# Spreading the attention layer's per-block VectorE epilogue over four steps of the software pipeline

A Trainium2 kernel in raw Bass, reviewed for correctness before it was run.

## The reference

~~~python
import numpy as np
import jax
import jax.numpy as jnp
def _softmax(x, axis=-1):
    return jax.nn.softmax(x, axis=axis)
def _gelu(x):
    return jax.nn.gelu(x, approximate=True)
def _silu(x):
    return jax.nn.silu(x)
def _sigmoid(x):
    return jax.nn.sigmoid(x)
def _layernorm(x, axis=-1, eps=1e-5):
    m = jnp.mean(x, axis=axis, keepdims=True)
    v = jnp.var(x, axis=axis, keepdims=True)
    return (x - m) / jnp.sqrt(v + eps)
def _scatter_add(tgt, idx, src, axis=0):
    return tgt.at[idx].add(src)
def _segment_sum(src, seg, n):
    return jax.ops.segment_sum(src, seg, n)
kernel_name = 'mk_adj_resnorm_d2_adj_256_1b742d'
def setup_inputs(seed: int = 0):
    np.random.seed(seed)
    _w = jnp.asarray
    def _rec_inputs():
        import jax
        import jax.numpy as jnp
        _gk = jax.random.key(seed)
        x = -0.0005207 + 1.001 * jax.random.normal(jax.random.fold_in(_gk, 1), (8192, 256), jnp.float32)
        _a = jax.random.bernoulli(jax.random.fold_in(_gk, 2), 0.00390625, (8192, 8192))
        _af = _a.astype(jnp.float32)
        _af = _af * jax.random.uniform(jax.random.fold_in(_gk, 3), (8192, 8192), jnp.float32, 0.05, 0.999999)
        adj = _af
        return x, adj
    x, adj = _rec_inputs()
    def _L0_gnn_setup():
        import jax, jax.numpy as jnp
        import numpy as np
        N = 8192
        D = 256
        DENSITY = 0.02
        key = jax.random.key(seed)
        k1, k2, k3, k4 = jax.random.split(key, 4)
        inputs = jax.random.normal(k1, (N, D), dtype=jnp.float32)
        vals = jax.random.uniform(k2, (N, N), dtype=jnp.float32, minval=0.1, maxval=1.0)
        mask = jax.random.uniform(k3, (N, N), dtype=jnp.float32) < DENSITY
        adj = jnp.where(mask, vals, 0.0)
        H_v = 0.1 * jax.random.normal(k4, (D, 1), dtype=jnp.float32)
        return {'inputs': inputs, 'adj': adj, 'H_v': H_v}
    _L0_gnn_all = _L0_gnn_setup()
    _L0_gnn_in = {k: v for k, v in _L0_gnn_all.items() if k in ('H_v', )}
    del _L0_gnn_all
    def _L1_gnn_setup():
        import jax, jax.numpy as jnp
        import numpy as np
        N = 8192
        D_IN = 256
        D_OUT = 256
        key = jax.random.key(seed)
        k1, k2, k3 = jax.random.split(key, 3)
        x = jax.random.normal(k1, (N, D_IN), dtype=jnp.float32)
        adj = jax.random.uniform(k2, (N, N), dtype=jnp.float32)
        W = jax.random.normal(k3, (D_OUT, D_IN), dtype=jnp.float32) * (1.0 / np.sqrt(D_IN))
        return {'x': x, 'adj': adj, 'W': W}
    _L1_gnn_all = _L1_gnn_setup()
    _L1_gnn_in = {k: v for k, v in _L1_gnn_all.items() if k in ('W', )}
    del _L1_gnn_all
    return {
        "x": x,
        "adj": adj,
        "L0_gnn_H_v": _L0_gnn_in["H_v"],
        "L1_gnn_W": _L1_gnn_in["W"],
    }
def reference(x, adj, L0_gnn_H_v, L1_gnn_W):
    import jax
    import jax.numpy as jnp
    def _L0_gnn_ref(inputs, adj, H_v):
        import jax, jax.numpy as jnp
        import numpy as np
        N = 8192
        D = 256
        DENSITY = 0.02
        scores = jnp.squeeze(inputs @ H_v, -1)
        mask = adj != 0.0
        logits = adj * scores[None, :]
        neg = jnp.asarray(jnp.finfo(logits.dtype).min, logits.dtype)
        logits = jnp.where(mask, logits, neg)
        m = jnp.max(logits, axis=1, keepdims=True)
        e = jnp.where(mask, jnp.exp(logits - m), 0.0)
        s = jnp.sum(e, axis=1, keepdims=True)
        weights = e / jnp.where(s > 0, s, 1.0)
        return weights @ inputs
    def _L1_gnn_ref(x, adj, W):
        import jax, jax.numpy as jnp
        import numpy as np
        N = 8192
        D_IN = 256
        D_OUT = 256
        A_hat = adj + jnp.eye(adj.shape[0], dtype=adj.dtype)
        d_inv_sqrt = jnp.sum(A_hat, axis=1) ** (-0.5)
        A_norm = d_inv_sqrt[:, None] * A_hat * d_inv_sqrt[None, :]
        support = x @ W.T
        out = A_norm @ support
        return jax.nn.relu(out)
    x = _layernorm(x + _L0_gnn_ref(x, adj, L0_gnn_H_v), axis=-1)
    x = _layernorm(x + _L1_gnn_ref(x, adj, L1_gnn_W), axis=-1)
    return x
_drawn_inputs = setup_inputs
def setup_inputs(seed=0):
    import zlib
    import numpy as np
    out = dict(_drawn_inputs(seed))
    spreads = {}
    factors = {}
    for name, (base, spread) in spreads.items():
        noise = np.random.default_rng([zlib.crc32(name.encode()), seed]).standard_normal(out[name].shape)
        drawn = base * np.exp(spread * noise) if base else spread * noise
        out[name] = jnp.asarray(drawn.astype(out[name].dtype))
    for name, factor in factors.items():
        out[name] = (out[name] * factor).astype(out[name].dtype)
    return out
~~~

## The kernel before

This version passed the check below.

Parts that the change does not touch are left out, as marked.

~~~python
from contextlib import ExitStack
import math
import concourse.bass as bass
from concourse import mybir
ALU = mybir.AluOpType
ACT = mybir.ActivationFunctionType
F32 = mybir.dt.float32
F16 = mybir.dt.float16
BF16 = mybir.dt.bfloat16
I32 = mybir.dt.int32
AX_X = mybir.AxisListType.X
P = 128
N = 8192
D = 256
NB = N // P
GROUP = 1024
TILES = GROUP // P
STEPS = N // GROUP
LOAD = 2048
LOADS = N // LOAD
SLOTS = 3
RING = 4
QUARTERS = 4
QUARTER = NB // QUARTERS
EPS = 1e-5
MASKED = -(2.0 ** 100)
EXP_SHIFT = 15.0 * math.log(2.0)
EARLY = 2
X_TOP = 2.0 ** 14
ROW = D + 4
def value(r, off):
    return SLOTS * r + off
def ahead(off, t, k, steps):
    more, k = divmod(k + steps, STEPS)
    return off + more, does(t, more), k
def does(t, lag):
    return t is None or 0 <= t + lag < NB
def graph_network(nc, x, adj, h_v, w, out):
    scores_row = nc.dram_tensor("scores_row", (NB, P), F32).ap()
    y_rows = nc.dram_tensor("y_rows", (N, ROW), F32).ap()
    x1_rows = nc.dram_tensor("x1_rows", (N, ROW), F32).ap()
    with ExitStack() as ctx:
        ident = ctx.enter_context(nc.sbuf_tensor("ident", [P, P], F32))
        least_sum = ctx.enter_context(nc.sbuf_tensor("least_sum", [P, 1], F32))
        attention_layer(nc, x, adj, h_v, scores_row, y_rows, ident, least_sum)
        convolution_layer(nc, adj, w, y_rows, x1_rows, out, ident, least_sum)
def attention_layer(nc, x, adj, h_v, scores_row, y_rows, ident, least_sum):
    MARK_AHEAD, SUM_AHEAD, SCALE_AHEAD, MASK_AHEAD = 18, 17, 16, 15
    EXP_AHEAD, PARTS_AHEAD, DMA_AHEAD, PE_AHEAD = 6, 4, 3, 2
    MARKS = 3
    HIGH_BY_DVE = [7]
    LOW_BY_DVE = [3, 7]
    with ExitStack() as ctx:
        def sb(name, shape, dt):
            return ctx.enter_context(nc.sbuf_tensor(name, shape, dt))
        def sem(name):
            return ctx.enter_context(nc.semaphore(name))
        x_parts = sb("x_parts", [P, NB, 2, D], F16)
        scores = sb("scores", [P, N], F32)
        logits = sb("logits", [P, SLOTS, N], F32)
        absent = sb("absent", [P, MARKS, GROUP], BF16)
        high = sb("high", [P, 2, GROUP], F16)
        wT_hi = sb("wT_hi", [P, RING, GROUP], F16)
        wT_lo = sb("wT_lo", [P, RING, GROUP], F16)
        y = sb("y", [P, SLOTS, ROW], F32)
        step_max = sb("step_max", [P, SLOTS, STEPS], F32)
        step_exp_sum = sb("step_exp_sum", [P, SLOTS, STEPS], F32)
        step_adj_sum = sb("step_adj_sum", [P, SLOTS, STEPS], F32)
        row_max = sb("row_max", [P, SLOTS], F32)
        exp_bias = sb("exp_bias", [P, SLOTS], F32)
        present = sb("present", [P, SLOTS], F32)
        adj_sum = sb("adj_sum", [P, SLOTS], F32)
        exp_sum = sb("exp_sum", [P, SLOTS], F32)
        exp_inv = sb("exp_inv", [P, SLOTS], F32)
        factor = sb("factor", [P, SLOTS], F32)
        carrier = sb("carrier", [P, STEPS], F32)
        stats = sb("stats", [P, 6], F32)
        mean_var = sb("mean_var", [P, 2], F32)
        x_all = logits[:, 1:3, :].rearrange("p a (t d) -> p (a t) d", d=D)
        early = wT_lo[:, :, :].rearrange("p a j -> p (a j)").bitcast(F32)
        h_row = early[:, 0:D]
        score_cols = early[:, D:D + NB]
        score_rows = early[0:NB, 2 * D:2 * D + P]
        ones = early[0:1, 3 * D:3 * D + P]
        squares = sb("squares", [P, QUARTERS], F32)
        top = sb("top", [P, 1], F32)
        small = sb("small", [1, 8], F32)
        gains = sb("gains", [P, 2], F32)
        turned = [ctx.enter_context(nc.psum_tensor(f"turned{i}", [P, GROUP], F32)) for i in range(2)]
        acc = [ctx.enter_context(nc.psum_tensor(f"acc{i}", [P, 2 * D], F32)) for i in range(SLOTS)]
        scores_turned, top_turned, spread = acc[1], acc[2][:, 0:P], acc[2][:, P:P + 2]
        h_in = sem("h_in")
        x_in = [sem(f"x_in{i}") for i in range(QUARTERS)]
        ident_zero = sem("ident_zero")
        ident_ready = sem("ident_ready")
        scored = sem("scored")
        scores_turn = sem("scores_turn")
        score_rows_ready = sem("score_rows_ready")
        scores_out = sem("scores_out")
        scores_in = [sem(f"scores_in{i}") for i in range(LOADS)]
        squared = sem("squared")
        topped = sem("topped")
        top_turn = sem("top_turn")
        bound_ready = sem("bound_ready")
        rooted = sem("rooted_bound")
        chain = sem("prepare_chain")
        gain_pair = sem("gain_pair")
        gain_spread = sem("gain_spread")
        gains_ready = sem("gains_ready")
        x_high = sem("x_high")
        x_low = sem("x_low")
        loaded = [sem(f"loaded{i}") for i in range(SLOTS * LOADS)]
        x_loaded = [sem(f"x_loaded{i}") for i in range(SLOTS)]
        marked = sem("marked")
        adj_summed = sem("adj_summed")
        scaled = sem("scaled")
        masked = sem("masked")
        max_found = sem("max_found")
        bias_ready = sem("bias_ready")
        exp_done = sem("exp_done")
        high_by_act = sem("high_by_act")
        high_by_dve = sem("high_by_dve")
        low_by_pool = sem("low_by_pool")
        low_by_dve = sem("low_by_dve")
        dma_turned = [sem(f"dma_turned{i}") for i in range(RING)]
        carried = sem("carried")
        pe_turned = sem("pe_turned")
        hi_ready = sem("hi_ready")
        lo_ready = sem("lo_ready")
        multiplied = sem("multiplied")
        least_started = sem("least_started")
        tail = sem("tail")
        slots_free = sem("slots_free")
        y_ready = sem("y_ready")
        y_stored = sem("y_stored")
        y_free = sem("y_free")
        TAIL_STEPS = 7
        PAIRS = STEPS // 2
        HIGH_BY_ACT = [k for k in range(1, STEPS, 2) if k not in HIGH_BY_DVE]
        LOW_BY_POOL = [k for k in range(1, STEPS, 2) if k not in LOW_BY_DVE]
        def periods(eng, period):
            for t in (-3, -2, -1, 0):
                period(0, t, t)
            with eng.Fori(0, 20) as r:
                for off in (1, 2, 3):
                    period(r, off, None)
            for t in (61, 62, 63, 64):
                period(0, t, t)
        def static_below(r, g, n):
            return isinstance(r, int) and g < n
        def await_dma_turned(eng, r, off, k):
            eng.wait_ge(dma_turned[k % RING], 32 * (2 * value(r, off) + k // RING + 1))
        def mark_place(off, k):
            return (off * STEPS + k) % MARKS
        def low_place(off, k):
            return logits[:, off % SLOTS, k * GROUP:k * GROUP + GROUP // 2].bitcast(F16)
        def await_part(eng, by_dve, dve_steps, by_other, other_steps, r, off, k):
            ready, steps = (by_dve, dve_steps) if k in dve_steps else (by_other, other_steps)
            eng.wait_ge(ready, len(steps) * value(r, off) + steps.index(k) + 1)
        def make_high(eng, r, off, k):
            n = PAIRS * value(r, off) + k // 2
            if not static_below(r, n, 2):
                await_dma_turned(eng, r, off + (k - 4) // STEPS, (k - 4) % STEPS)
            eng.wait_ge(exp_done, STEPS * value(r, off) + k + 1)
            return (high[:, k // 2 % 2, :], logits[:, off % SLOTS, k * GROUP:(k + 1) * GROUP])
        def subtract_high(eng, r, off, k):
            await_part(eng, high_by_dve, HIGH_BY_DVE, high_by_act, HIGH_BY_ACT, r, off, k)
            return eng.tensor_tensor(low_place(off, k),
                                     logits[:, off % SLOTS, k * GROUP:(k + 1) * GROUP],
                                     high[:, k // 2 % 2, :], ALU.subtract)
        block = ctx.enter_context(nc.Block())
        @block.sync
        def _(sp):
            sp.sem_inc(y_free, SLOTS)
            def load(r, off, c):
                sp.dma_start(logits[:, off % SLOTS, c * LOAD:(c + 1) * LOAD],
# ... lines 177 to 199 left out
            def store(r, off):
                sp.wait_ge(y_ready, value(r, off) + 1)
                sp.sem_inc(carried, 1)
                sp.dma_start(y_rows[bass.ds(value(r, off) * P, P), :],
                             y[:, off % SLOTS, :]).then_inc(y_stored, 16)
            def turn(r, off, k):
                await_part(sp, low_by_dve, LOW_BY_DVE, low_by_pool, LOW_BY_POOL, r, off, k)
                sp.sem_inc(carried, 1)
                g = STEPS * value(r, off) + k
                if not static_below(r, g, RING):
                    sp.wait_ge(multiplied, g - RING + 1)
                    sp.sem_inc(carried, 1)
                for to, of in ((wT_hi, high[:, k // 2 % 2, :]), (wT_lo, low_place(off, k))):
                    sp.dma_start_transpose(to[:, k % RING, :].rearrange("p (t i) -> p t i", i=P), of
                                           ).then_inc(dma_turned[k % RING], 16)
            def period(r, off, t):
                if t == -3:
                    prepare()
                for k in range(STEPS):
                    o, there, kk = ahead(off, t, k, DMA_AHEAD)
                    if there and kk % 2 == 1:
                        turn(r, o, kk)
                    if k == 1 and does(t, 0):
                        sp.wait_ge(y_free, value(r, off) + 1)
                        sp.sem_inc(carried, 1)
                        sp.dma_start(y[:, off % SLOTS, 0:D], x[bass.ds(value(r, off) * P, P), :]
                                     ).then_inc(x_loaded[off % SLOTS], 16)
                    if k % 2 == 0 and does(t, 0) and does(t, SLOTS):
                        sp.wait_ge(pe_turned, PAIRS * value(r, off) + k // 2 + 1)
                        sp.sem_inc(carried, 1)
                        await_dma_turned(sp, r, off, k + 1)
                        sp.sem_inc(carried, 1)
                        sp.wait_ge(adj_summed, STEPS * value(r, off) + k + SUM_AHEAD + 1)
                        sp.sem_inc(carried, 1)
                        load(r, off + SLOTS, k // 2)
                    if k == 7 and does(t, -1):
                        store(r, off - 1)
                if does(t, -1):
# ... lines 238 to 241 left out
        def _(pool):
# ... lines 243 to 246 left out
            def period(r, off, t):
                for k in range(STEPS):
                    o, there, _ = ahead(off, t, k, SCALE_AHEAD)
                    if there:
# ... lines 251 to 255 left out
                        pool.tensor_tensor(part, part, scores[:, k * GROUP:(k + 1) * GROUP],
                                           ALU.mult).then_inc(scaled, 1)
                    o, there, kk = ahead(off, t, k, PARTS_AHEAD)
                    if there and kk in LOW_BY_POOL:
# ... lines 260 to 262 left out
        def _(act):
# ... lines 264 to 290 left out
            def exponentiate(r, off, k):
                u = off % SLOTS
                part = logits[:, u, k * GROUP:(k + 1) * GROUP]
                if k == 0:
                    act.wait_ge(bias_ready, value(r, off) + 1)
                    act.wait_ge(slots_free, value(r, off) + 1)
                act.activation(part, part, ACT.Exp, bias=exp_bias[:, u:u + 1],
                               accum_out=step_exp_sum[:, u, k:k + 1]).then_inc(exp_done, 1)
            def high_from_psum(r, off, k):
                g = STEPS * value(r, off) + k
                act.wait_ge(pe_turned, PAIRS * value(r, off) + k // 2 + 1)
                if not static_below(r, g, RING):
                    act.wait_ge(multiplied, g - RING + 1)
                act.activation(wT_hi[:, k % RING, :], turned[k // 2 % 2][:, :],
                               ACT.Copy).then_inc(hi_ready, 1)
# ... lines 306 to 324 left out
        def _(dve):
            dve.sem_inc(slots_free, SLOTS)
            dve.memset(least_sum[:, :], 3.0e38).then_inc(least_started, 1)
            dve.memset(ones, 1.0)
            links = [0]
            def then(ins):
                links[0] += 1
                ins.then_inc(chain, 1)
                dve.wait_ge(chain, links[0])
            dve.wait_ge(h_in, 16)
            for t in range(NB):
# ... lines 336 to 339 left out
                dve.tensor_tensor_reduce(high[:, t % 2, 0:D], x_all[:, t, :], h_row, 1.0, 0.0,
                                         ALU.mult, ALU.add, score_cols[:, t:t + 1]
                                         ).then_inc(scored, 1)
            dve.wait_ge(squared, QUARTERS)
            dve.tensor_reduce(top[:, :], squares[:, :], AX_X, ALU.max).then_inc(topped, 1)
            dve.wait_ge(scores_turn, 1)
            dve.tensor_copy(score_rows, scores_turned[0:NB, 0:P]).then_inc(score_rows_ready, 1)
            dve.wait_ge(top_turn, 1)
            then(dve.tensor_reduce(small[:, 0:1], top_turned[0:1, :], AX_X, ALU.max))
            dve.tensor_scalar(small[:, 1:2], small[:, 0:1], 2.0 ** -100, None, ALU.max
                              ).then_inc(bound_ready, 1)
            dve.wait_ge(rooted, 1)
            then(dve.tensor_scalar(small[:, 3:4].bitcast(I32), small[:, 2:3].bitcast(I32),
                                   0x7F800000, None, ALU.bitwise_and))
            then(dve.reciprocal(small[:, 4:5], small[:, 3:4]))
            dve.tensor_scalar(small[:, 7:8], small[:, 3:4], 1.0 / X_TOP, None, ALU.mult)
            dve.tensor_scalar(small[:, 6:7], small[:, 4:5], X_TOP, None, ALU.mult
                              ).then_inc(gain_pair, 1)
            dve.wait_ge(gain_spread, 1)
            dve.tensor_copy(gains[:, :], spread).then_inc(gains_ready, 1)
            dve.wait_ge(gains_ready, 1)
            def x_low_part(q):
                dve.wait_ge(x_high, q + 1)
                rows = slice(q * QUARTER, (q + 1) * QUARTER)
                dve.scalar_tensor_tensor(out=x_parts[:, rows, 1, :], in0=x_all[:, rows, :],
                                         scalar=gains[:, 0:1], in1=x_parts[:, rows, 0, :],
                                         op0=ALU.mult, op1=ALU.subtract).then_inc(x_low, 1)
            def mark(r, off, k):
                u, g = off % SLOTS, STEPS * value(r, off) + k
                if k % 2 == 0:
                    dve.wait_ge(loaded[u * LOADS + k // 2], 16 * (r + off // SLOTS + 1))
                if not static_below(r, g, MARKS):
                    dve.wait_ge(masked, g - MARKS + 1)
                dve.tensor_scalar(absent[:, mark_place(off, k), :], logits[:, u, k * GROUP:(k + 1) * GROUP],
                                  0.0, MASKED, ALU.is_equal, ALU.mult).then_inc(marked, 1)
            def mask(r, off, k):
                u, g = off % SLOTS, STEPS * value(r, off) + k
                part = logits[:, u, k * GROUP:(k + 1) * GROUP]
                dve.wait_ge(marked, g + 1)
                dve.wait_ge(scaled, g + 1)
                dve.memset(carrier[:, k:k + 1], 0.0)
                dve.tensor_tensor_reduce(part, part, absent[:, mark_place(off, k), :], 1.0, 2 * MASKED,
                                         ALU.add, ALU.max,
                                         step_max[:, u, k:k + 1]).then_inc(masked, 1)
            def finish_max(r, off):
                u, b = off % SLOTS, value(r, off)
                dve.wait_ge(masked, STEPS * b + STEPS)
                dve.tensor_reduce(row_max[:, u:u + 1], step_max[:, u, :], AX_X,
                                  ALU.max).then_inc(max_found, 1)
                dve.wait_ge(adj_summed, STEPS * b + STEPS)
                dve.tensor_reduce(adj_sum[:, u:u + 1], step_adj_sum[:, u, :], AX_X, ALU.add)
                dve.wait_ge(max_found, b + 1)
                dve.tensor_scalar(present[:, u:u + 1], row_max[:, u:u + 1], MASKED / 2,
                                  gains[:, 1:2], ALU.is_gt, ALU.mult)
                dve.tensor_scalar(exp_bias[:, u:u + 1], row_max[:, u:u + 1], -1.0, EXP_SHIFT,
                                  ALU.mult, ALU.add).then_inc(bias_ready, 1)
            def low_from_psum(r, off, k):
                dve.wait_ge(hi_ready, PAIRS * value(r, off) + k // 2 + 1)
                dve.tensor_tensor(wT_lo[:, k % RING, :], turned[k // 2 % 2][:, :],
                                  wT_hi[:, k % RING, :], ALU.subtract).then_inc(lo_ready, 1)
            def finish_block(r, off):
                u, b = off % SLOTS, value(r, off)
                def follows(ins, n):
                    ins.then_inc(tail, 1)
                    dve.wait_ge(tail, TAIL_STEPS * b + n)
                dve.wait_ge(exp_done, STEPS * b + STEPS)
                dve.wait_ge(bias_ready, b + 1)
                follows(dve.tensor_reduce(exp_sum[:, u:u + 1], step_exp_sum[:, u, :], AX_X,
                                          ALU.add), 1)
                follows(dve.reciprocal(exp_inv[:, u:u + 1], exp_sum[:, u:u + 1]), 2)
                dve.wait_ge(x_loaded[u], 16 * (r + off // SLOTS + 1))
                dve.tensor_scalar(y[:, u, D:D + 1], adj_sum[:, u:u + 1], 1.0, None, ALU.add)
                dve.tensor_tensor(least_sum[:, :], least_sum[:, :], adj_sum[:, u:u + 1], ALU.min)
                follows(dve.tensor_tensor(factor[:, u:u + 1], exp_inv[:, u:u + 1],
                                          present[:, u:u + 1], ALU.mult), 3)
                dve.wait_ge(multiplied, STEPS * b + STEPS)
                follows(dve.scalar_tensor_tensor(out=y[:, u, 0:D], in0=acc[u][:, D:2 * D],
                                                 scalar=factor[:, u:u + 1], in1=y[:, u, 0:D],
                                                 op0=ALU.mult, op1=ALU.add), 4)
                follows(dve.scalar_tensor_tensor(out=y[:, u, 0:D], in0=acc[u][:, 0:D],
                                                 scalar=factor[:, u:u + 1], in1=y[:, u, 0:D],
                                                 op0=ALU.mult, op1=ALU.add), 5)
                follows(dve.bn_stats(stats[:, :], y[:, u, 0:D]), 6)
                dve.memset(y[:, u, D + 3:D + 4], 0.0)
                follows(dve.bn_aggr(mean_var[:, :], stats[:, :]), 7)
                dve.tensor_scalar(y[:, u, D + 1:D + 2], mean_var[:, 1:2], EPS, None, ALU.add)
                dve.tensor_copy(y[:, u, D + 2:D + 3], mean_var[:, 0:1]).then_inc(y_ready, 1)
                dve.sem_inc(slots_free, 1)
            def period(r, off, t):
                for k in range(STEPS):
                    o, there, kk = ahead(off, t, k, MASK_AHEAD)
                    if there:
                        mask(r, o, kk)
                        if kk == STEPS - 1:
                            finish_max(r, o)
                    o, there, kk = ahead(off, t, k, MARK_AHEAD)
                    if there:
                        mark(r, o, kk)
                    if t == -2 and k % 2 == 1:
                        x_low_part(k // 2)
                    o, there, kk = ahead(off, t, k, PE_AHEAD)
                    if there and kk % 2 == 0:
                        low_from_psum(r, o, kk)
                    o, there, kk = ahead(off, t, k, PARTS_AHEAD)
                    if there and kk in HIGH_BY_DVE:
                        to, of = make_high(dve, r, o, kk)
                        dve.tensor_copy(to, of).then_inc(high_by_dve, 1)
                    if there and kk in LOW_BY_DVE:
                        subtract_high(dve, r, o, kk).then_inc(low_by_dve, 1)
                    if k == 4 and does(t, -1):
                        finish_block(r, off - 1)
            periods(dve, period)
        @block.tensor
        def _(pe):
            pe.wait_ge(ident_ready, 1)
            pe.wait_ge(scored, NB)
            pe.transpose(scores_turned[0:NB, 0:P], score_cols, ident[:, :]
                         ).then_inc(scores_turn, 1)
            pe.wait_ge(topped, 1)
            pe.transpose(top_turned[0:1, :], top[:, 0:1], ident[:, :]).then_inc(top_turn, 1)
            pe.wait_ge(gain_pair, 1)
            pe.matmul(spread, ones, small[:, 6:8], start=True, stop=True
                      ).then_inc(gain_spread, 1)
            def turn(r, off, k):
                m = PAIRS * value(r, off) + k // 2
                pe.wait_ge(exp_done, STEPS * value(r, off) + k + 1)
                if not static_below(r, m, 2):
                    pe.wait_ge(lo_ready, m - 1)
                for i in range(TILES):
                    at = k * GROUP + i * P
                    mm = pe.transpose(turned[k // 2 % 2][:, i * P:(i + 1) * P],
                                      logits[:, off % SLOTS, at:at + P], ident[:, :])
                mm.then_inc(pe_turned, 1)
            def period(r, off, t):
                if does(t, 0):
                    if t == 0:
                        pe.wait_ge(x_low, QUARTERS)
                    pe.wait_ge(slots_free, value(r, off) + 1)
                for k in range(STEPS):
                    o, there, kk = ahead(off, t, k, PE_AHEAD)
                    if there and kk % 2 == 0:
                        turn(r, o, kk)
                    if not does(t, 0):
                        continue
                    if k % 2 == 0:
                        pe.wait_ge(lo_ready, PAIRS * value(r, off) + k // 2 + 1)
                    else:
                        await_dma_turned(pe, r, off, k)
                    for i in range(TILES):
                        j = k * TILES + i
                        tile = slice(i * P, (i + 1) * P)
                        pe.matmul(acc[off % SLOTS][:, :], wT_hi[:, k % RING, tile],
                                  x_parts[:, j, :, :].rearrange("p a d -> p (a d)"),
                                  start=(j == 0), stop=(j == NB - 1), skip_group_check=True)
                        mm = pe.matmul(acc[off % SLOTS][:, D:2 * D], wT_lo[:, k % RING, tile],
                                       x_parts[:, j, 0, :], start=False, stop=(j == NB - 1),
                                       skip_group_check=True)
                    mm.then_inc(multiplied, 1)
            periods(pe, period)
def convolution_layer(nc, adj, w, y_rows, x1_rows, out, ident, least_sum):
    with ExitStack() as ctx:
        def sb(name, shape, dt):
            return ctx.enter_context(nc.sbuf_tensor(name, shape, dt))
        support = sb("support", [P, NB, 2, D], F16)
        rows = sb("rows", [P, SLOTS, N], F32)
        step_top = sb("step_top", [P, SLOTS, STEPS], F32)
        prepare_support(nc, adj, w, y_rows, x1_rows, ident, least_sum, support, rows, step_top)
        aggregate(nc, adj, x1_rows, out, ident, support, rows, step_top)
def prepare_support(nc, adj, w, y_rows, x1_rows, ident, least_sum, support, rows, step_top):
    BUFS = 4
    PAIR = 2
    PAIRS = NB // PAIR
    LOOPS = 5
    LAST = 3 + LOOPS * BUFS
    LATE = LOOPS * GROUP
    with ExitStack() as ctx:
        def sb(name, shape, dt):
            return ctx.enter_context(nc.sbuf_tensor(name, shape, dt))
        def sem(name):
            return ctx.enter_context(nc.semaphore(name))
# ... lines 520 to 533 left out
        w_turned = ctx.enter_context(nc.psum_tensor("w_turned", [P, 2 * D], F32))
        extremes_turned = ctx.enter_context(nc.psum_tensor("extremes_turned", [P, 512], F32))
        spread = extremes_turned[:, 2 * P:2 * P + 2]
        turned = [ctx.enter_context(nc.psum_tensor(f"x1_turned{i}", [P, PAIR * D], F32))
                  for i in range(2)]
        product = [ctx.enter_context(nc.psum_tensor(f"product{i}", [P, PAIR * D], F32))
# ... lines 540 to 621 left out
        def _(act):
# ... lines 623 to 625 left out
            def period(r, off, t):
# ... lines 627 to 634 left out
                if has(t, -1):
                    act.wait_ge(product_done, m)
                    act.wait_ge(factors_ready, m)
                    for a in range(PAIR):
                        ins = act.activation(support_part(m - 1, a, 0),
                                             product[(off - 1) % BUFS][:, a * D:(a + 1) * D],
                                             ACT.Copy, scale=x1[:, (off - 1) % BUFS, a, D:D + 1])
                    ins.then_inc(support_hi, 1)
                if has(t, 1):
                    act.wait_ge(turn_done, m + 2)
# ... lines 645 to 657 left out
        def _(dve):
            links = [0]
            def follows(ins):
                links[0] += 1
                ins.then_inc(chain, 1)
                dve.wait_ge(chain, links[0])
            dve.memset(ones[:, :], 1.0)
            dve.memset(x1[:, :, :, D + 2:], 0.0)
            dve.tensor_scalar(extremes[:, 1:2], least_sum[:, :], 1.0, None, ALU.add).then_inc(chain, 1)
            links[0] += 1
            dve.wait_ge(w_loaded, 16)
# ... lines 669 to 699 left out
            def make_factors(u):
                dve.tensor_scalar(x1[:, u, :, D:D + 1], dinv[:, u, :, 0:1], gains[:, 0:1], None,
                                  ALU.mult)
                dve.tensor_scalar(x1[:, u, :, D + 1:D + 2], dinv[:, u, :, 0:1], gains[:, 1:2], None,
                                  ALU.mult).then_inc(factors_ready, 1)
            def period(r, off, t):
                m = BUFS * r + off
                if has(t, 3):
                    u = (off + 3) % BUFS
                    dve.wait_ge(rooted, m + 4)
                    if t is None or t + 3 >= BUFS:
                        dve.wait_ge(factors_ready, m + 3 - BUFS + 1)
                        dve.wait_ge(x1_by_act, m + 3 - BUFS + 1)
                    dve.reciprocal(dinv[:, u, :, :], root[:, u, :, :]).then_inc(inverted, 1)
                if has(t, 2):
                    u = (off + 2) % BUFS
# ... lines 716 to 729 left out
                if has(t, -1):
                    dve.wait_ge(support_hi, m)
                    for a in range(PAIR):
                        ins = dve.scalar_tensor_tensor(
# ... lines 734 to 736 left out
                            in1=support_part(m - 1, a, 0), op0=ALU.mult, op1=ALU.subtract)
                    ins.then_inc(support_lo, 1)
                if t is None and off - 5 in range(EARLY):
                    i = off - 5
# ... lines 741 to 797 left out
def aggregate(nc, adj, x1_rows, out, ident, support, rows, step_top):
    BY_PE = {2: 0, 4: 1, 7: 0}
    PE_ORDER = sorted(BY_PE)
    BY_DMA = [k for k in range(STEPS) if k not in BY_PE]
    PARTS_AHEAD, DMA_AHEAD, PE_AHEAD = 4, 3, 2
    with ExitStack() as ctx:
        def sb(name, shape, dt):
            return ctx.enter_context(nc.sbuf_tensor(name, shape, dt))
        def sem(name):
            return ctx.enter_context(nc.semaphore(name))
# ... lines 808 to 826 left out
        turned = [ctx.enter_context(nc.psum_tensor(f"a_turned{i}", [P, 2 * GROUP], F16)) for i in range(2)]
        acc = [ctx.enter_context(nc.psum_tensor(f"a_acc{i}", [P, 2 * D], F32)) for i in range(SLOTS)]
# ... lines 829 to 849 left out
        TAIL_STEPS = 6
        SCALING_STEPS = 4
# ... lines 852 to 868 left out
        def _(sp):
# ... lines 870 to 874 left out
            def turn(r, off, k):
# ... lines 876 to 878 left out
                if not (isinstance(r, int) and g < RING):
                    sp.wait_ge(multiplied, g - RING + 1)
                    sp.sem_inc(carried, 1)
                sp.dma_start_transpose(
# ... lines 883 to 885 left out
            def period(r, off, t):
                if does(t, 0):
                    sp.wait_ge(slots_free, value(r, off) + 1)
                    sp.dma_start(x1[:, off % SLOTS, :], x1_rows[bass.ds(value(r, off) * P, P), :]
                                 ).then_inc(x1_loaded[off % SLOTS], 16)
                for k in range(STEPS):
# ... lines 892 to 900 left out
                    if k == 5 and does(t, -1):
                        b = value(r, off - 1)
                        sp.wait_ge(tail, TAIL_STEPS * b + TAIL_STEPS)
                        sp.dma_start(out[bass.ds(b * P, P), :], result[:, (off - 1) % SLOTS, :]
                                     ).then_inc(stored, 16)
# ... lines 906 to 910 left out
        def _(act):
# ... lines 912 to 919 left out
            def evacuate(r, off, k):
# ... lines 921 to 923 left out
                if not (isinstance(r, int) and g < RING):
                    act.wait_ge(multiplied, g - RING + 1)
                act.activation(aT[:, k % RING, :, :].rearrange("p a j -> p (a j)"),
                               turned[BY_PE[k]][:, :], ACT.Copy).then_inc(evacuated, 1)
# ... lines 928 to 947 left out
        def _(dve):
# ... lines 949 to 951 left out
            def find_top(r, off, k):
# ... lines 953 to 956 left out
                dve.tensor_reduce(step_top[:, u, k:k + 1], rows[:, u, k * GROUP:(k + 1) * GROUP],
                                  AX_X, ALU.max, apply_absolute_value=True).then_inc(topped, 1)
            def find_scale(r, off):
                u, b = off % SLOTS, value(r, off)
                def follows(ins, n):
                    ins.then_inc(scaling, 1)
                    dve.wait_ge(scaling, SCALING_STEPS * b + n)
                if not (isinstance(r, int) and b < EARLY):
# ... lines 965 to 972 left out
                dve.tensor_scalar(scale[:, u:u + 1], top[:, u, 2:3], X_TOP, None,
                                  ALU.mult).then_inc(scale_ready, 1)
            def low_part(r, off, k):
                g = STEPS * value(r, off) + k
                u = off % SLOTS
                dve.wait_ge(hi_ready, g + 1)
                dve.scalar_tensor_tensor(out=parts[:, k % RING, 1, :],
                                         in0=rows[:, u, k * GROUP:(k + 1) * GROUP],
                                         scalar=scale[:, u:u + 1], in1=parts[:, k % RING, 0, :],
                                         op0=ALU.mult, op1=ALU.subtract).then_inc(lo_ready, 1)
            def add_parts(r, off):
                u, b = off % SLOTS, value(r, off)
                hi = support[:, bass.ds(b, 1), 0, :].rearrange("p a d -> p (a d)")
                lo = support[:, bass.ds(b, 1), 1, :].rearrange("p a d -> p (a d)")
                dve.tensor_tensor(own[:, :], hi, lo, ALU.add).then_inc(tail, 1)
                dve.wait_ge(multiplied, STEPS * b + STEPS)
                dve.wait_ge(tail, TAIL_STEPS * b + 1)
                dve.scalar_tensor_tensor(out=total_lo[:, :], in0=acc[u][:, D:2 * D],
                                         scalar=inv_scale[:, u:u + 1], in1=own[:, :],
                                         op0=ALU.mult, op1=ALU.add).then_inc(tail, 1)
                dve.wait_ge(tail, TAIL_STEPS * b + 2)
                dve.scalar_tensor_tensor(out=total[:, :], in0=acc[u][:, 0:D],
                                         scalar=inv_scale[:, u:u + 1], in1=total_lo[:, :],
                                         op0=ALU.mult, op1=ALU.add).then_inc(totalled, 1)
            def add_residual(r, off):
                u, b = off % SLOTS, value(r, off)
                dve.wait_ge(message_ready, b + 1)
                dve.tensor_tensor(y[:, :], message[:, u, :], x1[:, u, 0:D],
                                  ALU.add).then_inc(tail, 1)
                dve.wait_ge(tail, TAIL_STEPS * b + 3)
                dve.bn_stats(stats[:, :], y[:, :]).then_inc(tail, 1)
                dve.wait_ge(tail, TAIL_STEPS * b + 4)
                dve.memset(carrier[:, :], 0.0)
                dve.bn_aggr(mean_var[:, :], stats[:, :]).then_inc(varied, 1)
            def normalise(r, off):
                u, b = off % SLOTS, value(r, off)
                dve.wait_ge(rooted, b + 1)
                dve.reciprocal(rstd[:, :], root[:, :]).then_inc(tail, 1)
                dve.wait_ge(tail, TAIL_STEPS * b + 5)
                dve.wait_ge(result_free, b + 1)
                dve.tensor_scalar(result[:, u, :], y[:, :], mean_var[:, 0:1], rstd[:, 0:1],
                                  ALU.subtract, ALU.mult).then_inc(tail, 1)
                dve.sem_inc(slots_free, 1)
            def period(r, off, t):
# ... lines 1017 to 1035 left out
        def _(pe):
# ... lines 1037 to 1054 left out
            def period(r, off, t):
                if does(t, 0):
                    pe.wait_ge(slots_free, value(r, off) + 1)
                for k in range(STEPS):
                    o, there, kk = ahead(off, t, k, PE_AHEAD)
# ... lines 1060 to 1064 left out
                    for i in range(TILES):
# ... lines 1066 to 1070 left out
                        mm = pe.matmul(acc[off % SLOTS][:, D:2 * D], aT[:, k % RING, 1, tile],
                                       support[:, j, 0, :], start=False, stop=(j == NB - 1),
                                       skip_group_check=True)
                    mm.then_inc(multiplied, 1)
            periods(pe, period)
def kernel(**inputs):
# ... lines 1077 to 1081 left out
    for name in ("x", "adj", "L0_gnn_H_v", "L1_gnn_W"):
        a = np.ascontiguousarray(inputs[name])
        arrays[f"in_{name}"] = a
        args.append(nc.dram_tensor(f"in_{name}", a.shape, mybir.dt.from_np(a.dtype),
                                   kind="ExternalInput").ap())
    out = nc.dram_tensor("out_0", (N, D), F32, kind="ExternalOutput").ap()
# ... lines 1088 to 1091 left out
~~~

## The change

The end-of-block work on VectorE (softmax denominator, scaling the accumulator, residual add, row statistics) was one serial chain at step 4, and each link waited for the one before it. The change cuts `finish_block` into eight pieces and issues two per step, in steps 2 to 5. One piece goes between `mask` and `mark`, the other between the high-part copy and the low-part subtraction, so that independent VectorE work covers the completion latency of each link. A small `tail_carrier` tensor gives `bn_aggr` a preceding instruction to hold its wait.

~~~diff
--- before.py
+++ after.py
@@ -73,8 +73,9 @@
         exp_sum = sb("exp_sum", [P, SLOTS], F32)
         exp_inv = sb("exp_inv", [P, SLOTS], F32)
         factor = sb("factor", [P, SLOTS], F32)
         carrier = sb("carrier", [P, STEPS], F32)
+        tail_carrier = sb("tail_carrier", [P, 1], F32)
         stats = sb("stats", [P, 6], F32)
         mean_var = sb("mean_var", [P, 2], F32)
         x_all = logits[:, 1:3, :].rearrange("p a (t d) -> p (a t) d", d=D)
         early = wT_lo[:, :, :].rearrange("p a j -> p (a j)").bitcast(F32)
@@ -134,8 +135,9 @@
         y_ready = sem("y_ready")
         y_stored = sem("y_stored")
         y_free = sem("y_free")
         TAIL_STEPS = 7
+        TAIL_FROM = 2
         PAIRS = STEPS // 2
         HIGH_BY_ACT = [k for k in range(1, STEPS, 2) if k not in HIGH_BY_DVE]
         LOW_BY_POOL = [k for k in range(1, STEPS, 2) if k not in LOW_BY_DVE]
         def periods(eng, period):
@@ -396,43 +398,54 @@
             def low_from_psum(r, off, k):
                 dve.wait_ge(hi_ready, PAIRS * value(r, off) + k // 2 + 1)
                 dve.tensor_tensor(wT_lo[:, k % RING, :], turned[k // 2 % 2][:, :],
                                   wT_hi[:, k % RING, :], ALU.subtract).then_inc(lo_ready, 1)
-            def finish_block(r, off):
+            def finish_block(r, off, n):
                 u, b = off % SLOTS, value(r, off)
-                def follows(ins, n):
-                    ins.then_inc(tail, 1)
+                if n:
                     dve.wait_ge(tail, TAIL_STEPS * b + n)
-                dve.wait_ge(exp_done, STEPS * b + STEPS)
-                dve.wait_ge(bias_ready, b + 1)
-                follows(dve.tensor_reduce(exp_sum[:, u:u + 1], step_exp_sum[:, u, :], AX_X,
-                                          ALU.add), 1)
-                follows(dve.reciprocal(exp_inv[:, u:u + 1], exp_sum[:, u:u + 1]), 2)
-                dve.wait_ge(x_loaded[u], 16 * (r + off // SLOTS + 1))
-                dve.tensor_scalar(y[:, u, D:D + 1], adj_sum[:, u:u + 1], 1.0, None, ALU.add)
-                dve.tensor_tensor(least_sum[:, :], least_sum[:, :], adj_sum[:, u:u + 1], ALU.min)
-                follows(dve.tensor_tensor(factor[:, u:u + 1], exp_inv[:, u:u + 1],
-                                          present[:, u:u + 1], ALU.mult), 3)
-                dve.wait_ge(multiplied, STEPS * b + STEPS)
-                follows(dve.scalar_tensor_tensor(out=y[:, u, 0:D], in0=acc[u][:, D:2 * D],
-                                                 scalar=factor[:, u:u + 1], in1=y[:, u, 0:D],
-                                                 op0=ALU.mult, op1=ALU.add), 4)
-                follows(dve.scalar_tensor_tensor(out=y[:, u, 0:D], in0=acc[u][:, 0:D],
-                                                 scalar=factor[:, u:u + 1], in1=y[:, u, 0:D],
-                                                 op0=ALU.mult, op1=ALU.add), 5)
-                follows(dve.bn_stats(stats[:, :], y[:, u, 0:D]), 6)
-                dve.memset(y[:, u, D + 3:D + 4], 0.0)
-                follows(dve.bn_aggr(mean_var[:, :], stats[:, :]), 7)
-                dve.tensor_scalar(y[:, u, D + 1:D + 2], mean_var[:, 1:2], EPS, None, ALU.add)
-                dve.tensor_copy(y[:, u, D + 2:D + 3], mean_var[:, 0:1]).then_inc(y_ready, 1)
-                dve.sem_inc(slots_free, 1)
+                if n == 0:
+                    dve.wait_ge(exp_done, STEPS * b + STEPS)
+                    dve.wait_ge(bias_ready, b + 1)
+                    dve.tensor_reduce(exp_sum[:, u:u + 1], step_exp_sum[:, u, :], AX_X,
+                                      ALU.add).then_inc(tail, 1)
+                elif n == 1:
+                    dve.reciprocal(exp_inv[:, u:u + 1], exp_sum[:, u:u + 1]).then_inc(tail, 1)
+                    dve.wait_ge(x_loaded[u], 16 * (r + off // SLOTS + 1))
+                    dve.tensor_scalar(y[:, u, D:D + 1], adj_sum[:, u:u + 1], 1.0, None, ALU.add)
+                    dve.tensor_tensor(least_sum[:, :], least_sum[:, :], adj_sum[:, u:u + 1],
+                                      ALU.min)
+                elif n == 2:
+                    dve.tensor_tensor(factor[:, u:u + 1], exp_inv[:, u:u + 1],
+                                      present[:, u:u + 1], ALU.mult).then_inc(tail, 1)
+                elif n == 3:
+                    dve.wait_ge(multiplied, STEPS * b + STEPS)
+                    dve.scalar_tensor_tensor(out=y[:, u, 0:D], in0=acc[u][:, D:2 * D],
+                                             scalar=factor[:, u:u + 1], in1=y[:, u, 0:D],
+                                             op0=ALU.mult, op1=ALU.add).then_inc(tail, 1)
+                elif n == 4:
+                    dve.scalar_tensor_tensor(out=y[:, u, 0:D], in0=acc[u][:, 0:D],
+                                             scalar=factor[:, u:u + 1], in1=y[:, u, 0:D],
+                                             op0=ALU.mult, op1=ALU.add).then_inc(tail, 1)
+                elif n == 5:
+                    dve.bn_stats(stats[:, :], y[:, u, 0:D]).then_inc(tail, 1)
+                    dve.memset(y[:, u, D + 3:D + 4], 0.0)
+                elif n == 6:
+                    dve.memset(tail_carrier[:, :], 0.0)
+                    dve.bn_aggr(mean_var[:, :], stats[:, :]).then_inc(tail, 1)
+                else:
+                    dve.tensor_scalar(y[:, u, D + 1:D + 2], mean_var[:, 1:2], EPS, None, ALU.add)
+                    dve.tensor_copy(y[:, u, D + 2:D + 3], mean_var[:, 0:1]).then_inc(y_ready, 1)
+                    dve.sem_inc(slots_free, 1)
             def period(r, off, t):
                 for k in range(STEPS):
                     o, there, kk = ahead(off, t, k, MASK_AHEAD)
                     if there:
                         mask(r, o, kk)
                         if kk == STEPS - 1:
                             finish_max(r, o)
+                    if TAIL_FROM <= k < TAIL_FROM + 4 and does(t, -1):
+                        finish_block(r, off - 1, 2 * (k - TAIL_FROM))
                     o, there, kk = ahead(off, t, k, MARK_AHEAD)
                     if there:
                         mark(r, o, kk)
                     if t == -2 and k % 2 == 1:
@@ -443,12 +456,12 @@
                     o, there, kk = ahead(off, t, k, PARTS_AHEAD)
                     if there and kk in HIGH_BY_DVE:
                         to, of = make_high(dve, r, o, kk)
                         dve.tensor_copy(to, of).then_inc(high_by_dve, 1)
+                    if TAIL_FROM <= k < TAIL_FROM + 4 and does(t, -1):
+                        finish_block(r, off - 1, 2 * (k - TAIL_FROM) + 1)
                     if there and kk in LOW_BY_DVE:
                         subtract_high(dve, r, o, kk).then_inc(low_by_dve, 1)
-                    if k == 4 and does(t, -1):
-                        finish_block(r, off - 1)
             periods(dve, period)
         @block.tensor
         def _(pe):
             pe.wait_ge(ident_ready, 1)
~~~

## The check

The check is the build for the chip, then a run in the instruction-level simulator with its race detector on. The run must end, and the outputs must be finite and agree with the reference within bounds. The ways it can end:

A. it passes
B. a data race: two accesses to the same memory (SBUF, PSUM or DRAM) that nothing orders, a PSUM bank conflict among them
C. a semaphore race: a wait that different increments can meet, or an increment or clear that is not ordered with a wait and can change what the wait sees
D. deadlock or hang: instructions wait on each other for ever, whether the build finds the cycle, the simulator stops, or the run times out
E. NaN or inf turns up in an output or on the way
F. wrong values: finite, but they differ from the reference by more than the check allows
G. a read of memory that was never written or still holds another tile's data, or an access out of bounds
H. the build refuses the kernel: no space, an operand or instruction that the hardware rules do not allow, or a check of the builder such as low-precision accumulation
I. the chip stops the program with an error

## The review, before the run

**The chain on `tail`.** Pieces 0 to 6 each increment `tail` once, which makes seven per block and matches `TAIL_STEPS = 7`. Each piece n after piece 0 first executes `dve.wait_ge(tail, TAIL_STEPS * b + n)`. Piece 1 therefore waits for 7b+1 from the reduce, and piece 7 waits for 7b+7 from `bn_aggr`. Only VectorE increments `tail`, in program order, so no other increment can meet a wait.

The Trainium skill (VectorE: DVE Perf Modes) says that program order alone does not make a same-engine read-after-write safe, so every link needs its wait:
- `exp_sum` to `exp_inv`: wait 1.
- `exp_inv` to `factor`: wait 2.
- `factor` to the first accumulate: wait 3.
- First to second accumulate of `y`: wait 4.
- `y` to `bn_stats`: wait 5.
- `stats` to `bn_aggr`: wait 6.
- `mean_var` to its readers: wait 7.

**Coverage of pieces.** For k = 2..5 the calls pass n = 0,2,4,6 and then n = 1,3,5,7, interleaved as 0..7 in order. Both calls have the guard `does(t, -1)`. It is false for t = -3..0 and true in the `Fori` and for t = 61..64, so blocks 0 to 63 are each finished once. The inserted calls do not reassign `there` or `kk`, so the `LOW_BY_DVE` test still uses the `PARTS_AHEAD` values.

**Buffers shared with the interleaved work.** `mask`, `mark`, `low_from_psum`, `make_high` and `subtract_high` touch `carrier`, `logits`, `absent`, `step_max`, `wT_*`, `turned` and `high`. The epilogue touches none of these. `finish_max` runs at k = 0 for block t+1, and the epilogue serves block t-1. Their slots differ modulo 3, so `adj_sum` and `present` do not collide. The next `finish_max` on the epilogue's slot, for block t+2, comes at k = 0 of period t+1, after piece 7.

**Single buffers.** `stats`, `mean_var`, `least_sum` and `tail_carrier` are reused by every block. Every reuse is behind a `tail` wait whose increment follows the previous use in program order. A separate `tail_carrier` is right, since the columns of `carrier` belong to `mask`.

**`y`, slot and store.** `dve.wait_ge(x_loaded[u], ...)` in piece 1 precedes every access to `y`. The memset of column D+3 now sits in piece 5, before the `tensor_copy` that increments `y_ready`, so the store sees it. `slots_free` rises only after wait 7b+7, which covers the reads of `acc[u]` and `step_exp_sum`. PE works on `acc[t % 3]` while VectorE reads the bank of block t-1.

**Deadlock.** Piece 3 now waits at k = 3 for `multiplied` = 8t, where it used to wait at k = 4. At k = 2, `low_from_psum(t, 4)` already needs PE's turn at step 2 of period t, which PE issues after all multiplies of block t-1. The earlier wait therefore adds no dependency.

`y_ready` and `slots_free` move from k = 4 to k = 5. SP stores at k = 7, and VectorE up to k = 5 needs only loads from period t-1 and transposes already issued. At k = 2 of period t, ACT begins exponentiating block t+1 and needs `slots_free` ≥ t+2. That means blocks up to t-2, which finish in period t-1.

**Space.** The large attention tensors with `ident` come to about 226.9 kB per partition, and the small ones bring the total to roughly 227.4 to 228.2 kB, depending on padding. The 224 KiB of active SBUF that the Trainium skill gives (SBUF — State Buffer) is 229,376 bytes. The old kernel fitted, so the full 16 KiB descriptor scratch cannot be reserved. One more [P, 1] tensor should fit.

**Numerics.** The operations and their order within a block are unchanged, so results should be bit-identical. All operands are written before they are read.

**Least trusted place.** Piece 6 deserves the least trust: the wait is held by `tail_carrier`'s memset, and `bn_aggr` relies on it. The old memset of `y` column D+3 did the same job in the same position, so the pattern is already proven. The remaining SBUF margin is second.

Chances: A 0.89, B 0.04, C 0.01, D 0.02, E 0.005, F 0.01, G 0.005, H 0.015, I 0.005.

Forecast: A

## The result

The version passed the check.

## Why

The eight pieces of `finish_block` are the old chain in its old order, and each data link keeps its wait. For k = 2..5 the calls pass n = 0,2,4,6 and then n = 1,3,5,7, so the pieces run as 0 to 7.

**Counts on `tail`.** Pieces 0 to 6 increment once each, which gives seven per block and matches `TAIL_STEPS = 7`. Each piece n after piece 0 opens with `dve.wait_ge(tail, TAIL_STEPS * b + n)`, so wait n stands for the increment of piece n-1. An eighth increment with the same constant would let each later block's waits be met too early, by one more per block (not run).

**Which blocks are finished.** `does(t, -1)` is false in the four opening periods and true in the loop and in periods 61 to 64, so blocks 0 to 63 are finished once each. The last step used is k = 5, inside `range(STEPS)`. With `TAIL_FROM = 5`, pieces 6 and 7 would fall on k = 8 and never be issued; `y_ready` would stay at zero and SP's `store` would wait for ever (not run).

**Slots read while other work runs between the pieces.** In period t the epilogue serves block t-1. `finish_max` ran at k = 0 for block t+1, which is another slot modulo 3. The next `finish_max` on the epilogue's slot is for block t+2, at k = 0 of period t+1, after piece 7. So `adj_sum` and `present` keep their values from k = 2 to k = 5.

**PSUM.** Pieces 3 and 4 read `acc[u]` behind `dve.wait_ge(multiplied, STEPS * b + STEPS)`. PE writes that bank again for block t+2, after `slots_free` reaches t+3, which needs block t-1 finished. The `sem_inc` stands in piece 7, behind wait 7b+7, so both reads have completed. Moving it into piece 4, right after the second accumulate, would release the bank with no wait on that read (not run).

**No new cycle.** Piece 3 waits at k = 3 for `multiplied` = 8t. At k = 2, `low_from_psum` for step 4 of block t already needed PE's turn in period t, issued after all multiplies of block t-1. In period 64 there is no such call, but PE issues block 63's multiplies in period 63, and they need nothing that VectorE issues in period 64. `slots_free` now rises at k = 5; ACT needs block t-2 finished at k = 2 of period t, and that happened in period t-1. SP asks for `y_ready` only at k = 7.

**Single buffers.** `stats`, `mean_var` and `least_sum` are rewritten one block later, behind waits on increments that follow the last use. Column D+3 of `y` is cleared in piece 5, before the `tensor_copy` that increments `y_ready`.

**Carrier.** A memset still stands between the wait for 7b+6 and `bn_aggr`, as in the passing version; `add_residual` likewise has one between its own `tail` wait and its `bn_aggr`.

The evidence does not settle whether `bn_aggr` needs that memset, since no version without it is shown. Nor does it settle whether the spreading saves time, since no timing is shown. The one result is the pass of the whole version; the reasons above come from the code.

## On a chip

The pass leaves open whether the values and the ordering hold at the chip's own timing, and whether the spread chain is any faster. The Trainium skill (VectorE: DVE Perf Modes) reports stale same-engine reads without a semaphore on trn2; by the code every link of the spread chain has its `tail` wait, but no chip run is shown.

## The review in hindsight

The forecast was right. The deciding steps were the count of seven increments per block against `TAIL_STEPS`, and the comparison of the new wait on `multiplied` at k = 3 with what `low_from_psum` already required at k = 2. Tracing the move of `slots_free` from k = 4 to k = 5 up to ACT's need, one period later, closed another way to a hang.

One gap is real. "The earlier wait therefore adds no dependency" rests on a call that exists only while block t exists, so it does not cover period 64, where piece 3 waits for 512. The conclusion stands there because PE issues its last multiplies in period 63. The review also did not trace piece 3 standing ahead of `subtract_high` at k = 3, whose increment SP's `turn` waits for; the same k = 2 argument covers it.

## What to carry to other kernels

When a serial tail is split over pipeline steps, count the increments per trip against the stride in the waits, and check that every piece falls on a step the loop really has, in the first and last trips too. For each wait that moves earlier and each release that moves later, find the other engine's first need and see whether an existing wait already implied it. Keep a wait or an explicit drain on each dependent same-engine link on VectorE even when other instructions now stand in between.
